# A change to a kernel

A Trainium2 kernel in raw Bass. Each change is traced through the code before it is run; then its result is given, and at the end why.

## The inputs

From the reference program:

~~~python
kernel_name = 'mk_metaformer_d2_conv_nchw128_r2_895375'
~~~

The reference program's inputs, by name, type and shape:

~~~text
x: float32 [8, 64, 112, 112]
L0_conv_wq: float32 [32, 64]
L0_conv_wk: float32 [32, 64]
L0_conv_wv: float32 [32, 64]
L0_conv_wo: float32 [64, 32]
L0_conv_bn_gamma: float32 [64]
L0_conv_bn_beta: float32 [64]
L0_conv_bn_mean: float32 [64]
L0_conv_bn_var: float32 [64]
L0_ffn_router_w: float32 [64, 8]
L0_ffn_router_b: float32 [8]
L0_ffn_expert_w: float32 [8, 64, 64]
L0_ffn_expert_b: float32 [8, 64]
L1_conv_pos: float32 [1, 64, 8, 8]
L1_conv_W_in: float32 [64, 256]
L1_conv_conv_w: float32 [128, 4]
L1_conv_conv_b: float32 [128]
L1_conv_W_xproj: float32 [128, 36]
L1_conv_W_dt: float32 [4, 128]
L1_conv_b_dt: float32 [128]
L1_conv_A_log: float32 [128, 16]
L1_conv_Dp: float32 [128]
L1_conv_W_out: float32 [128, 64]
L1_ffn_gate_w: float32 [32, 64]
L1_ffn_gate_b: float32 [32]
L1_ffn_weight1: float32 [32, 65, 256]
L1_ffn_weight2: float32 [32, 257, 64]
~~~

## The kernel

This version passes the check below. Parts that the changes do not touch are left out, as marked.

~~~python
from contextlib import ExitStack
import concourse.bass as bass
from concourse import mybir
F32 = mybir.dt.float32
BF16 = mybir.dt.bfloat16
U32 = mybir.dt.uint32
ALU = mybir.AluOpType
ACT = mybir.ActivationFunctionType
AX = mybir.AxisListType
P = 128
C = 64
WIN = 7
# ... lines 13 to 15 left out
WS = 8
ST = WS * WS
CONV = 4
NS = 16
RK = 4
DI = 128
EC = 32
HID = 256
TOPK = 8
BANK = 512
# ... lines 26 to 32 left out
RC = 8
# ... lines 34 to 37 left out
def program(nc, x, wq, wk, wv, wo, gamma, beta, mean, var, router_w, router_b, expert_w, expert_b,
            pos, w_in, conv_w, conv_b, w_xproj, w_dt, b_dt, a_log, d_skip, w_out,
            gate_w, gate_b, weight1, weight2, out, x2, x3, logits, tokens):
    B, _, H, W = x.shape
    HW = H * W
    NP = B // 2
    TA = WIN * W
    NWA = W // WIN
    SA = H // WIN
    TB = WS * W
# ... lines 48 to 55 left out
    with ExitStack() as top:
        def sbuf(name, shape, dt=F32, on=top):
            return on.enter_context(nc.sbuf_tensor(name, shape, dt))
        def psum(name, shape, dt=F32, on=top):
            return on.enter_context(nc.psum_tensor(name, shape, dt))
# ... lines 61 to 88 left out
        w_z = sbuf("w_z", [P, 2, DI])
        w_conv = sbuf("w_conv", [P, 2, CONV, DI])
        conv_bias = sbuf("conv_bias", [P, 1])
# ... lines 92 to 94 left out
        w_dt_full = sbuf("w_dt_full", [P, DI])
        dt_bias = sbuf("dt_bias", [P, 1])
        decay = sbuf("decay", [P, 4, 4])
        spread = sbuf("spread", [P, 4, P])
        w_bc = sbuf("w_bc", [P, 4, 2 * NS])
        rows_bc = sbuf("rows_bc", [P, 8, P], BF16)
        fold = sbuf("fold", [P, 32])
        skip = sbuf("skip", [P, P])
# ... lines 103 to 106 left out
        eps_bn = sbuf("eps_bn", [P, 1])
        eps_6 = sbuf("eps_6", [P, 1])
        one_col = sbuf("one_col", [P, 1])
        with ExitStack() as st:
# ... lines 111 to 117 left out
            rest = sbuf("rest", [48, P], on=st)
# ... lines 119 to 253 left out
        def phase_a():
            HALF = SA // SLOTS
            with ExitStack() as st:
                def sb(name, shape, dt=F32):
                    return [sbuf(f"{name}{i}", shape, dt, st) for i in range(SLOTS)]
                xt = sb("a_x", [P, TA])
                sq = sb("a_sq", [P, TA])
# ... lines 261 to 281 left out
                def sems(name, turn=1):
                    return new_sems("a_" + name, SLOTS, turn)
                pads_zero = new_sem("a_pads")
                x_loaded, stored = sems("loaded", 16), sems("stored", 16)
                xc_ready, sq_ready, var_ready, ln_ready, rstd_ready = (sems(n) for n in ("xc", "sq", "var", "ln", "rstd"))
# ... lines 287 to 291 left out
                xc2_ready, sq2_ready, var2_ready, ln2_ready, rstd2_ready, xn_ready = (
# ... lines 293 to 295 left out
                gate_ready, xg_ready, moe_ready = (sems(n, NE) for n in ("gate", "xg", "moe"))
# ... lines 297 to 302 left out
                with nc.Block() as block:
# ... lines 304 to 364 left out
                    def _(dve):
                        v = nc.vector
                        dve.wait_ge(pads_zero, 2 * SLOTS)
                        with dve.Fori(1, NP * HALF + 1) as it:
# ... lines 369 to 406 left out
                            bias = b_router[0:W, :].unsqueeze(1).broadcast_to(shape)
# ... lines 408 to 411 left out
                            def rows(t):
# ... lines 413 to 491 left out
                    def _(pe):
                        mm = nc.tensor.matmul
                        pe.wait_ge(pads_zero, 2 * SLOTS)
                        def strip(dst, weight, src):
                            for a, b in banks(TA):
                                last = mm(dst[:, a:b], weight, src[:, a:b], start=True, stop=True)
                            return last
                        with pe.Fori(1, NP * HALF + 1) as it:
# ... lines 500 to 578 left out
                            for s in range(SLOTS):
                                for n in range(3):
                                    for a, b in banks(TA):
                                        last = mm(pa[s][:, a:b], b_exp3[:, n, :], gt[s][:, a:b], start=False, stop=(n == 2))
                                last.then_inc(acc_ready[s], 1)
# ... lines 584 to 611 stand in the diff
                def ring(name, n):
                    return [sb(f"{name}{i}", [P, TB]) for i in range(n)]
                def sem(name, turn=1):
                    return new_sem("b_" + name, turn)
                def sems(name, n=2, turn=1):
                    return [sem(f"{name}{i}", turn) for i in range(n)]
                xt = sb("x", [P, TB])
                xr = sb("xr", [P, TB])
                sq = sb("sq", [P, TB])
                xc = sb("xc", [P, TB])
                seq = sb("seq", [P, NWB, CONV - 1 + ST])
                resets = sb("resets", [P, NWB])
                x3s = sb("x3s", [P, TB])
                sq2 = sb("sq2", [P, TB])
                xl = sb("xl", [P, TB])
# ... lines 627 to 634 stand in the diff
                bt = ring("bt", 2)
                ct = ring("ct", 2)
                aa = ring("a", RA)
# ... lines 638 to 650 stand in the diff
                high_ready, mid_ready, parts_ready, skip_ready, yz_ready = (
                    sems(n) for n in ("high", "mid", "parts", "skip", "yz"))
# ... lines 653 to 658 stand in the diff
                def win(t):
                    return t[:, 0:TB].rearrange("p (r w c) -> p r w c", r=WS, c=WS)
                def seqs(t):
                    return t[:, 0:TB].rearrange("p (w r c) -> p r w c", r=WS, c=WS)
# ... lines 663 to 665 left out
                def wait_made(eng, core, name, it, kind):
                    w, c = place(core, name, it, kind)
                    eng.wait_ge(made[w], c + 2)
                    return ww[w]
                def wait_moved(eng, core, name, it, kind):
                    w, c = place(core, name, it, kind)
                    eng.wait_ge(moved[w], c + 2)
                def read(core, name, it, kind):
                    return moved[place(core, name, it, kind)[0]]
                def before(i, it, kind):
                    if i:
                        return 0, it, kind
                    return (-1, it, kind) if kind == FIRST else (1, it - 1, MIDDLE)
# ... lines 679 to 688 left out
                with nc.Block() as block:
                    @block.sync
                    def _(sp):
# ... lines 692 to 716 left out
                        sp.wait_ge(x3_stored, 16 * (N + 1))
                        sp.wait_ge(lg_stored, 16 * (N + 1))
                        sp.wait_ge(tok_stored, 32 * (N + 1))
                    @block.gpsimd
                    def _(pool):
                        def tile(t, i, it, kind):
                            s = UNIT * i + t
                            wait_block(pool, "C", t, i, it, kind)
                            pool.wait_ge(h_ready[s % RA], used(it, s, RA) + 1)
# ... lines 726 to 749 stand in the diff
                        turn(N, LAST)
                    @block.scalar
                    def _(act):
                        a = nc.scalar.activation
                        def move(core, name, it, kind, dst, func=ACT.Copy, rows=P, cols=slice(0, TB), **more):
                            w = wait_made(act, core, name, it, kind)
                            a(dst, w[0:rows, cols], func, **more).then_inc(read(core, name, it, kind), 1)
                        def move_spread(core, b, name, it, kind, i, cur):
                            if cur is not None:
                                s = UNIT * i + 12 + b
                                act.wait_ge(a_ready[s % RA], used(cur, s, RA) + 1)
                            move(core, f"{name}dt{b}", it, kind, dts[b][:])
                            if cur is not None:
                                act.wait_ge(b_ready[s % RB], used(cur, s, RB) + 1)
                            move(core, f"{name}du{b}", it, kind, dus[b][:])
                        def move_block(core, name, m, it, kind, i, cur):
                            if cur is not None:
                                s = UNIT * i + 4 * (m - 2) + 3
                                if name[-2:] in ("nB", "B1", "B2", "B3"):
                                    act.wait_ge(b_ready[s % RB], used(cur, s, RB) + 1)
                                else:
                                    act.wait_ge(hc_ready[s % RC], used(cur, s, RC) + 1)
# ... lines 772 to 812 stand in the diff
                            act.wait_ge(tok_stored, 32 * o)
# ... lines 814 to 822 stand in the diff
                                wait_spread(act, "dt", t, *here)
                                act.wait_ge(h_ready[s % RA], used(it, s, RA))
                                a(aa[s % RA][:], dts[t % 4][:], ACT.Exp,
# ... lines 826 to 878 stand in the diff
                        move_spread(-1, 2, "n", 0, FIRST, 0, None)
                        move_block(-1, "nC", 0, 0, FIRST, 0, None)
                        for i in range(2):
                            core(i, 1, FIRST)
                        with act.Fori(2, N) as it:
                            for i in range(2):
                                core(i, it, MIDDLE)
# ... lines 886 to 892 stand in the diff
                        v = nc.vector
                        def inputs(t, i, it, kind):
                            s = UNIT * i + t
                            wait_spread(dve, "du", t, i, it, kind)
                            wait_block(dve, "B", t, i, it, kind)
                            dve.wait_ge(h_ready[(s - RB) % RA], used(it, s - RB, RA) + 1)
                            v.tensor_tensor(bb[s % RB][:], dus[t % 4][:], bt[t // 4 % 2][:], ALU.mult).then_inc(b_ready[s % RB], 1)
                        def scan(s, it):
                            dve.wait_ge(a_ready[s % RA], used(it, s, RA) + 1)
                            dve.wait_ge(b_ready[s % RB], used(it, s, RB) + 1)
                            dve.wait_ge(hc_ready[(s - RA) % RC], used(it, s - RA, RC) + 1)
                            v.tensor_tensor_scan(hh[s % RA][:], aa[s % RA][:], bb[s % RB][:], 0.0,
                                                 ALU.mult, ALU.add).then_inc(h_ready[s % RA], 1)
                        def norm(core, it, kind, o, seq_free):
                            dve.wait_ge(rstd_ready, o + 1)
                            wait_moved(dve, core, "xc", it, kind)
# ... lines 909 to 939 stand in the diff
                            dve.wait_ge(xr_loaded, 16 * o + 16)
                            v.tensor_tensor(win(x3s), seqs(w), win(xr), ALU.add).then_inc(read(core, "out", it, kind), 1)
                        def final_norm(core, it, kind, o):
                            dve.wait_ge(rstd2_ready, o + 1)
# ... lines 944 to 972 stand in the diff
                            for i in range(2):
                                core(i, it, MIDDLE)
                        for i in range(2):
                            core(i, N, LAST)
# ... lines 977 to 981 left out
                    def _(pe):
                        mm = nc.tensor.matmul
                        def product(core, name, it, kind):
                            w, c = place(core, name, it, kind)
                            pe.wait_ge(moved[w], c + 1)
                            return ww[w]
                        def strip(core, name, it, kind, weight, src, rows=slice(0, P)):
                            w = product(core, name, it, kind)
                            for lo, hi in banks(TB):
                                last = mm(w[rows, lo:hi], weight, src[:, lo:hi], start=True, stop=True)
                            last.then_inc(made[place(core, name, it, kind)[0]], 1)
                        def windows(core, name, it, kind, weights, shifts):
                            w = product(core, name, it, kind)
                            for lo, hi in banks(TB):
                                for n, (weight, shift) in enumerate(zip(weights, shifts)):
                                    last = mm(w[:, lo:hi], weight, seq[:, lo // ST:hi // ST, shift:shift + ST],
                                              start=(n == 0), stop=(n == len(weights) - 1))
                            last.then_inc(made[place(core, name, it, kind)[0]], 1)
                        def norm_start(core, it, kind, o):
                            pe.wait_ge(x_loaded, 16 * o + 16)
                            strip(core, "xc", it, kind, center[:], xt)
# ... lines 1003 to 1030 stand in the diff
                                s = UNIT * i + 4 * row + b
                                pe.wait_ge(hc_ready[s % RC], used(it, s, RC) + 1)
# ... lines 1033 to 1039 stand in the diff
                            for i in range(2):
                                pe.wait_ge(yz_ready[i], o + 1)
                            w = product(core, "out", it, kind)
                            for lo, hi in banks(TB):
                                for i in range(2):
                                    last = mm(w[C * i:C * i + C, lo:hi], w_out_t[:], yz[i][:, lo:hi], start=True, stop=True)
                            last.then_inc(made[place(core, "out", it, kind)[0]], 1)
                        def final_norm_start(core, it, kind, o):
                            wait_moved(pe, core, "out", it, kind)
                            strip(core, "xc2", it, kind, center[:], x3s)
                        def final_norm_end(core, it, kind, o):
                            pe.wait_ge(sq2_ready, o + 1)
                            strip(core, "var2", it, kind, average[:], sq2)
                        def final_products(core, it, kind, o):
                            pe.wait_ge(xl_ready, o + 1)
                            strip(core, "lgp", it, kind, w_gate[:], xl, rows=slice(0, 2 * EC))
                            for name, n0, n1 in (("tok0", 0, 4), ("tok1", 4, NCH)):
                                w = product(core, name, it, kind)
                                for n in range(n0, n1):
# ... lines 1059 to 1123 stand in the diff
                        spread_block(-1, 2, "n", 0, FIRST, 0, None)
                        state_block(-1, "nC", 4, 0, FIRST, 0)
                        for i in range(2):
                            core(i, 1, FIRST)
# ... lines 1128 to 1137 left out
        def phase_c():
            IMG = min(4, B)
            R = IMG * EC
            CK = TB if HW // TB % 2 == 0 else TB // 2
            NK = HW // CK
            with ExitStack() as st:
                def sb(name, shape, dt=F32):
                    return sbuf("c_" + name, shape, dt, st)
                def sem(name, turn=0):
                    return new_sem("c_" + name, turn)
# ... lines 1148 to 1161 left out
                rows = sb("rows", [R, TOPK, C])
# ... lines 1163 to 1183 left out
                for tile in range(B // IMG):
# ... lines 1185 to 1190 left out
                    with nc.Block() as block:
# ... lines 1192 to 1283 left out
                        def _(pe):
                            mm = nc.tensor.matmul
# ... lines 1286 to 1342 left out
~~~

## The check

Each version is built for the chip and then run in the instruction-level simulator with its race detector on. The run must end, and the outputs must be finite and agree with the reference within bounds. A version can fail by a data race, a semaphore race, a deadlock, NaN or inf, wrong values, a read of memory that it has not written, or a refusal by the build. The simulator fills memory that was never written with NaN and refuses most reads of bytes that still belong to an earlier tile.

## Change 1, to the kernel above

~~~diff
--- before.py
+++ after.py
@@ -584,28 +584,31 @@
         def phase_b():
             N = NP * SB
             final = ("out", "xc2", "var2", "lgp", "tok0", "tok1")
-            ahead = ("xc", "var", "z", "conv", "pre", "xp", "ndt0", "ndu0", "ndt1", "ndu1", "nB", "ndt2", "ndu2", "nC")
-            core0 = ("dt3", "du3", "B1", "C1", "z", "conv", "B2", "C2", "out", "pre", "xc2", "var2", "xp", "B3", "C3",
+            ahead = ("xc", "var", "conv0", "conv1", "z0", "z1", "pre0", "pre1", "xp0", "xp1",
+                     "ndt0", "ndu0", "ndt1", "ndu1", "nB", "ndt2", "ndu2", "nC")
+            core0 = ("dt3", "du3", "B1", "C1", "out", "B2", "C2", "xc", "xc2", "var", "var2", "B3", "C3",
                      "lgp", "tok0", "tok1", "ndt0", "ndu0", "ndt1", "ndu1", "nB", "ndt2", "ndu2", "nC")
-            core1 = ("dt3", "du3", "xc", "B1", "C1", "var", "z", "conv", "B2", "C2", "pre", "xp", "B3", "C3",
-                     "ndt0", "ndu0", "ndt1", "ndu1", "nB", "ndt2", "ndu2", "nC")
+            core1 = ("dt3", "du3", "B1", "C1", "conv0", "conv1", "z0", "z1", "B2", "C2", "pre0", "pre1", "B3", "C3",
+                     "xp0", "xp1", "ndt0", "ndu0", "ndt1", "ndu1", "nB", "ndt2", "ndu2", "nC")
             whole = [(0, n) for n in core0] + [(1, n) for n in core1]
             first_turn = [(0, n) for n in core0 if n not in final]
-            last_turn = [(0, n) for n in core0] + [(1, n) for n in core1 if n not in ahead] + [(2, n) for n in final]
+            last_turn = ([(0, n) for n in core0 if n not in ("xc", "var")] +
+                         [(1, n) for n in core1 if n not in ahead] + [(2, n) for n in final])
             TURN = len(whole)
-            assert TURN % 2 == 0 and N >= 3
+            NW = 3
+            assert TURN % NW == 0 and N >= 3
             MIDDLE, FIRST, LAST = "middle", "first", "last"
             def place(core, name, it, kind):
                 if core == -1:
                     c = ahead.index(name)
                 elif core == 0 and kind == FIRST:
                     c = len(ahead) + first_turn.index((0, name))
-                elif core >= 1 and kind == LAST:
+                elif kind == LAST:
                     c = len(ahead) - len(final) + TURN * (N - 1) + last_turn.index((core, name))
                 else:
                     c = len(ahead) - len(final) - TURN + whole.index((core, name))
-                    return c % 2, it * (TURN // 2) + c // 2
-                return c % 2, c // 2
+                    return c % NW, it * (TURN // NW) + c // NW
+                return c % NW, c // NW
             with ExitStack() as st:
                 def sb(name, shape, dt=F32):
                     return sbuf("b_" + name, shape, dt, st)
@@ -627,8 +630,12 @@
                 lg = sb("lg", [2 * EC, TB])
                 tok = sb("tok", [P, TB])
                 gate = ring("gate", 2)
+                gate_next = sb("gate_next", [P, TB])
                 yz = ring("yz", 2)
-                u, dt, dtu, t1, t2, rest = (sb(n, [P, TB]) for n in ("u", "dt", "dtu", "t1", "t2", "rest"))
+                u = ring("u", 2)
+                dt = ring("dt", 2)
+                dtu = ring("dtu", 2)
+                rest = sq
                 parts = [sb(f"parts{i}", [P, TB], BF16) for i in range(2)]
                 dts = ring("dts", 4)
                 dus = ring("dus", 4)
@@ -638,13 +645,13 @@
                 bb = ring("b", RB)
                 hh = ring("h", RA)
                 hc = ring("hc", RC)
-                ww = [psum(f"b_w{i}", [P, 2 * BANK], F32, st) for i in range(2)]
-                yy = [psum(f"b_y{i}", [P, 2 * BANK], F32, st) for i in range(2)]
+                ww = [psum(f"b_w{i}", [P, 2 * BANK], F32, st) for i in range(NW)]
+                yy = psum("b_y", [P, 2 * BANK], F32, st)
                 pads_zero = sem("pads", 0)
                 x_loaded, xr_loaded, x3_stored, lg_stored = (sem(n, 16) for n in ("loaded", "xrl", "x3st", "lgst"))
                 tok_stored = sem("tokst", 32)
-                made = sems("made")
-                moved = sems("moved")
+                made = sems("made", NW)
+                moved = sems("moved", NW)
                 sq_ready, rstd_ready, xn_ready, seq_ready = (sem(n) for n in ("sq", "rstd", "xn", "seq"))
                 abs_ready, e_ready, l_ready, dt_ready, dtu_ready, reset_ready = (
                     sems(n) for n in ("abs", "e", "l", "dt", "dtu", "reset"))
@@ -653,6 +660,7 @@
                 a_ready, h_ready = (sems(n, RA, TILES // RA) for n in ("a", "h"))
                 b_ready = sems("b", RB, TILES // RB)
                 hc_ready = sems("hc", RC, TILES // RC)
+                gate1_ready = sem("gate1")
                 folded = sem("fold", 8)
                 sq2_ready, rstd2_ready, xl_ready = (sem(n) for n in ("sq2", "rstd2", "xl"))
                 nc.all_engine_barrier()
@@ -726,24 +734,23 @@
                             if t % 4 == 0:
                                 pool.wait_ge(folded, 8 * it + s // 4 - RC // 4 + 1)
                             nc.gpsimd.tensor_tensor(hc[s % RC][:], hh[s % RA][:], ct[t // 4 % 2][:], ALU.mult).then_inc(hc_ready[s % RC], 1)
-                        def products(i, o, cur):
-                            if cur is not None:
-                                wait_moved(pool, cur[0], "du3", *cur[1:])
+                        def products(i, o):
                             pool.wait_ge(dt_ready[i], o + 1)
-                            nc.gpsimd.tensor_tensor(dtu[:], dt[:], u[:], ALU.mult).then_inc(dtu_ready[i], 1)
+                            nc.gpsimd.tensor_tensor(dtu[i][:], dt[i][:], u[i][:], ALU.mult).then_inc(dtu_ready[i], 1)
                             pool.wait_ge(dtu_ready[i], o + 1)
-                            first = dt[:].rearrange("p (w t) -> p w t", t=ST)[:, :, 0]
+                            first = dt[i][:].rearrange("p (w t) -> p w t", t=ST)[:, :, 0]
                             nc.gpsimd.tensor_tensor(first, first, resets[:], ALU.add).then_inc(reset_ready[i], 1)
                         def turn(it, kind):
                             for i in range(2):
                                 for t in range(UNIT):
                                     tile(t, i, it, kind)
-                                    if t == 9 and not (i and kind == LAST):
-                                        products(1 - i, it + i, (i, it, kind))
+                                    if i and kind != LAST and t in (11, 13):
+                                        products((t - 11) // 2, it + 1)
                         nc.gpsimd.memset(seq[:], 0.0).then_inc(pads_zero, 1)
                         nc.gpsimd.memset(resets[:], RESET).then_inc(pads_zero, 1)
                         pool.wait_ge(pads_zero, 2)
-                        products(0, 1, None)
+                        for i in range(2):
+                            products(i, 1)
                         turn(1, FIRST)
                         with pool.Fori(2, N) as it:
                             turn(it, MIDDLE)
@@ -772,41 +779,46 @@
                             move(core, name, it, kind, (bt if "B" in name else ct)[m % 2][:])
                         def norm_start(core, it, kind, o):
                             act.wait_ge(seq_ready, o)
+                            act.wait_ge(parts_ready[1], o)
                             w = wait_made(act, core, "xc", it, kind)
                             a(sq[:], w[:, 0:TB], ACT.Square).then_inc(sq_ready, 1)
                             a(xc[:], w[:, 0:TB], ACT.Copy).then_inc(read(core, "xc", it, kind), 1)
-                        def norm_end(core, it, kind):
-                            move(core, "var", it, kind, sq[:], ACT.Ln, bias=eps_6[:])
-                            wait_moved(act, core, "var", it, kind)
-                            a(sq[:], sq[:], ACT.Exp, scale=-0.5).then_inc(rstd_ready, 1)
-                        def silus(core, it, kind, i, o):
-                            act.wait_ge(yz_ready[i], o)
-                            move(core, "z", it, kind, gate[i][:], ACT.Silu)
-                            act.wait_ge(skip_ready[1 - i], o + i)
-                            act.wait_ge(dtu_ready[1 - i], o + i)
-                            move(core, "conv", it, kind, u[:], ACT.Silu, bias=conv_bias[:])
-                        def softplus_start(core, it, kind, i, o):
-                            act.wait_ge(dt_ready[1 - i], o + i)
-                            w = wait_made(act, core, "pre", it, kind)
-                            a(t1[:], w[:, 0:TB], ACT.Abs, bias=dt_bias[:]).then_inc(abs_ready[i], 1)
-                            a(t2[:], w[:, 0:TB], ACT.Relu, bias=dt_bias[:]).then_inc(read(core, "pre", it, kind), 1)
-                        def softplus_exp(i, o):
-                            act.wait_ge(abs_ready[i], o + 1)
-                            a(t1[:], t1[:], ACT.Exp, scale=-1.0).then_inc(e_ready[i], 1)
-                        def softplus_ln(i, o):
-                            act.wait_ge(e_ready[i], o + 1)
-                            a(t1[:], t1[:], ACT.Ln, bias=one_col[:]).then_inc(l_ready[i], 1)
-                        def high_part(core, it, kind, i):
-                            w = wait_made(act, core, "xp", it, kind)
-                            a(parts[i][:], w[:, 0:TB], ACT.Copy).then_inc(high_ready[i], 1)
+                        def norm_ends(core, it, kind, names):
+                            steps = {"var": (sq, eps_6, rstd_ready), "var2": (sq2, eps_bn, rstd2_ready)}
+                            for name in names:
+                                move(core, name, it, kind, steps[name][0][:], ACT.Ln, bias=steps[name][1][:])
+                            for name in names:
+                                wait_moved(act, core, name, it, kind)
+                                a(steps[name][0][:], steps[name][0][:], ACT.Exp, scale=-0.5).then_inc(steps[name][2], 1)
+                        def silus(core, it, kind, o):
+                            for i in range(2):
+                                act.wait_ge(skip_ready[i], o)
+                                act.wait_ge(dtu_ready[i], o)
+                                move(core, f"conv{i}", it, kind, u[i][:], ACT.Silu, bias=conv_bias[:])
+                            act.wait_ge(yz_ready[0], o)
+                            move(core, "z0", it, kind, gate[0][:], ACT.Silu)
+                            act.wait_ge(gate1_ready, o)
+                            move(core, "z1", it, kind, gate_next[:], ACT.Silu)
+                        def softplus_start(core, it, kind, o):
+                            for i in range(2):
+                                w = wait_made(act, core, f"pre{i}", it, kind)
+                                a(dtu[i][:], w[:, 0:TB], ACT.Abs, bias=dt_bias[:]).then_inc(abs_ready[i], 1)
+                                a(dt[i][:], w[:, 0:TB], ACT.Relu, bias=dt_bias[:]).then_inc(read(core, f"pre{i}", it, kind), 1)
+                            for i in range(2):
+                                act.wait_ge(abs_ready[i], o + 1)
+                                a(dtu[i][:], dtu[i][:], ACT.Exp, scale=-1.0).then_inc(e_ready[i], 1)
+                        def softplus_end(o):
+                            for i in range(2):
+                                act.wait_ge(e_ready[i], o + 1)
+                                a(dtu[i][:], dtu[i][:], ACT.Ln, bias=one_col[:]).then_inc(l_ready[i], 1)
+                        def high_parts(core, it, kind):
+                            for i in range(2):
+                                w = wait_made(act, core, f"xp{i}", it, kind)
+                                a(parts[i][:], w[:, 0:TB], ACT.Copy).then_inc(high_ready[i], 1)
                         def final_norm_start(core, it, kind):
                             w = wait_made(act, core, "xc2", it, kind)
                             a(sq2[:], w[:, 0:TB], ACT.Square).then_inc(sq2_ready, 1)
                             a(xl[:], w[:, 0:TB], ACT.Copy).then_inc(read(core, "xc2", it, kind), 1)
-                        def final_norm_end(core, it, kind):
-                            move(core, "var2", it, kind, sq2[:], ACT.Ln, bias=eps_bn[:])
-                            wait_moved(act, core, "var2", it, kind)
-                            a(sq2[:], sq2[:], ACT.Exp, scale=-0.5).then_inc(rstd2_ready, 1)
                         def final_moves(core, it, kind, o):
                             act.wait_ge(lg_stored, 16 * o)
                             move(core, "lgp", it, kind, lg[:], ACT.Identity, rows=2 * EC, bias=b_gate[:])
@@ -814,9 +826,9 @@
                             move(core, "tok0", it, kind, tok[:, 0:BANK], cols=slice(0, BANK))
                             move(core, "tok1", it, kind, tok[:, BANK:TB], cols=slice(0, TB - BANK))
                         def core(i, it, kind):
-                            ends = kind == LAST and i == 1
-                            finals = kind != FIRST and i == 0
-                            n, o = 1 - i, it + i
+                            prepares = i == 1 and kind != LAST
+                            norms = i == 0 and kind != LAST
+                            finals = i == 0 and kind != FIRST
                             here = (i, it, kind)
                             for t in range(UNIT):
                                 s = UNIT * i + t
@@ -826,53 +838,49 @@
                                   scale=decay[:, t % 4, t // 4:t // 4 + 1]).then_inc(a_ready[s % RA], 1)
                                 if t == 0:
                                     move_spread(i, 3, "", it, kind, i - 1, it)
-                                    if i and not ends:
-                                        norm_start(i, it, kind, o)
                                 if t == 1:
                                     move_block(i, "B1", 1, it, kind, i, it)
                                 if t == 2:
                                     move_block(i, "C1", 1, it, kind, i, it)
-                                    if i and not ends:
-                                        norm_end(i, it, kind)
-                                if t == 5 and not ends:
-                                    silus(i, it, kind, n, o)
-                                if t == 6:
+                                if t == 7 and prepares:
+                                    silus(*here, it + 1)
+                                if t == 6 + i:
                                     move_block(i, "B2", 2, it, kind, i, it)
                                     move_block(i, "C2", 2, it, kind, i, it)
-                                if t == 8:
-                                    if not ends:
-                                        softplus_start(i, it, kind, n, o)
-                                    if finals:
-                                        final_norm_start(i, it, kind)
-                                    if not ends:
-                                        softplus_exp(n, o)
+                                if t == 7 and norms:
+                                    norm_start(*here, it + 1)
+                                if t == 8 and finals:
+                                    final_norm_start(*here)
+                                if t == 9 and i == 0:
+                                    norm_ends(*here, ["var"] * norms + ["var2"] * finals)
+                                if t == 9 and prepares:
+                                    softplus_start(*here, it + 1)
                                 if t == 9:
-                                    if finals:
-                                        final_norm_end(i, it, kind)
-                                    if not ends:
-                                        softplus_ln(n, o)
-                                        high_part(i, it, kind, n)
                                     move_block(i, "B3", 3, it, kind, i, it)
                                 if t == 10:
                                     move_block(i, "C3", 3, it, kind, i, it)
+                                    if prepares:
+                                        softplus_end(it + 1)
+                                        high_parts(*here)
                                 if t == 12 and finals:
-                                    final_moves(i, it, kind, it - 1)
-                                if t == 13 and not ends:
+                                    final_moves(*here, it - 1)
+                                if kind == LAST and i:
+                                    continue
+                                if t == 13:
                                     move_spread(i, 0, "n", it, kind, i, it)
-                                if t == 14 and not ends:
+                                if t == 14:
                                     move_spread(i, 1, "n", it, kind, i, it)
                                     move_block(i, "nB", 4, it, kind, i, it)
-                                if t == 15 and not ends:
+                                if t == 15:
                                     move_spread(i, 2, "n", it, kind, i, it)
                                     move_block(i, "nC", 4, it, kind, i, it)
                         here = (-1, 0, FIRST)
                         norm_start(*here, 1)
-                        norm_end(*here)
-                        silus(*here, 0, 1)
-                        softplus_start(*here, 0, 1)
-                        softplus_exp(0, 1)
-                        softplus_ln(0, 1)
-                        high_part(*here, 0)
+                        norm_ends(*here, ["var"])
+                        silus(*here, 1)
+                        softplus_start(*here, 1)
+                        softplus_end(1)
+                        high_parts(*here)
                         move_spread(-1, 0, "n", 0, FIRST, 0, None)
                         move_spread(-1, 1, "n", 0, FIRST, 0, None)
                         move_block(-1, "nB", 0, 0, FIRST, 0, None)
@@ -886,7 +894,7 @@
                         for i in range(2):
                             core(i, N, LAST)
                         final_norm_start(2, N, LAST)
-                        final_norm_end(2, N, LAST)
+                        norm_ends(2, N, LAST, ["var2"])
                         final_moves(2, N, LAST, N)
                     @block.vector
                     def _(dve):
@@ -909,31 +917,34 @@
                             v.tensor_tensor(xc[:], xc[:], sq[:], ALU.mult).then_inc(xn_ready, 1)
                             dve.wait_ge(xn_ready, o + 1)
                             if seq_free:
-                                wait_moved(dve, 0, "conv", it, kind)
+                                wait_moved(dve, before(0, it, kind)[0], "z1", *before(0, it, kind)[1:])
                             v.tensor_tensor(seq[:, :, CONV - 1:].rearrange("p w (r c) -> p r w c", c=WS), win(xc),
                                             pos_t[:].rearrange("p (r c) -> p r c", c=WS).unsqueeze(2).broadcast_to([P, WS, NWB, WS]),
                                             ALU.add).then_inc(seq_ready, 1)
                         def steps(i, o, cur):
                             dve.wait_ge(l_ready[i], o + 1)
-                            wait_moved(dve, *cur[0:1], "pre", *cur[1:])
-                            if cur[0] >= 0:
-                                wait_moved(dve, cur[0], "dt3", *cur[1:])
-                                dve.wait_ge(dtu_ready[1 - i], o + i)
-                            v.tensor_tensor(dt[:], t1[:], t2[:], ALU.add).then_inc(dt_ready[i], 1)
+                            wait_moved(dve, cur[0], f"pre{i}", *cur[1:])
+                            v.tensor_tensor(dt[i][:], dt[i][:], dtu[i][:], ALU.add).then_inc(dt_ready[i], 1)
                         def low_parts(i, o, cur):
                             h = slice(C, P)
-                            w = wait_made(dve, cur[0], "xp", *cur[1:])
+                            w = wait_made(dve, cur[0], f"xp{i}", *cur[1:])
                             dve.wait_ge(high_ready[i], o + 1)
                             dve.wait_ge(parts_ready[1 - i], o + i)
-                            v.tensor_tensor(rest[h, :], w[h, 0:TB], parts[i][h, :], ALU.subtract).then_inc(read(cur[0], "xp", *cur[1:]), 1)
-                            wait_moved(dve, cur[0], "xp", *cur[1:])
+                            v.tensor_tensor(rest[h, :], w[h, 0:TB], parts[i][h, :], ALU.subtract).then_inc(read(cur[0], f"xp{i}", *cur[1:]), 1)
+                            wait_moved(dve, cur[0], f"xp{i}", *cur[1:])
                             v.tensor_copy(parts[i][h, :], rest[h, :]).then_inc(mid_ready[i], 1)
                             dve.wait_ge(mid_ready[i], o + 1)
                             q = slice(96, P)
                             v.tensor_tensor(parts[i][q, :], rest[q, :], parts[i][q, :], ALU.subtract).then_inc(parts_ready[i], 1)
-                        def gated(i, it, rows):
+                        def gated(i, o, rows):
                             dve.wait_ge(folded, rows)
-                            v.tensor_tensor(yz[i][:], yy[i][:, 0:TB], gate[i][:], ALU.mult).then_inc(yz_ready[i], 1)
+                            if i:
+                                dve.wait_ge(gate1_ready, o + 1)
+                            v.tensor_tensor(yz[i][:], yy[:, 0:TB], gate[i][:], ALU.mult).then_inc(yz_ready[i], 1)
+                        def gate_over(it, kind):
+                            wait_moved(dve, before(0, it, kind)[0], "z1", *before(0, it, kind)[1:])
+                            dve.wait_ge(yz_ready[1], it)
+                            v.tensor_copy(gate[1][:], gate_next[:]).then_inc(gate1_ready, 1)
                         def residual(core, it, kind, o):
                             w = wait_made(dve, core, "out", it, kind)
                             dve.wait_ge(x3_stored, 16 * o)
@@ -944,29 +955,31 @@
                             wait_moved(dve, core, "xc2", it, kind)
                             v.tensor_tensor(xl[:], xl[:], sq2[:], ALU.mult).then_inc(xl_ready, 1)
                         def core(i, it, kind):
-                            ends = kind == LAST and i == 1
                             finals = kind != FIRST and i == 0
-                            n, o, here = 1 - i, it + i, (i, it, kind)
+                            here = (i, it, kind)
                             for t in range(UNIT):
                                 s = UNIT * i + t
                                 inputs(t, *here)
                                 if not (kind == FIRST and s == 0):
                                     scan(s - 1, it)
-                                if t == 4 and i and not ends:
-                                    norm(*here, o, True)
-                                if t == 5 and not (kind == FIRST and i == 0):
-                                    gated(1 - i, it, 8 * it + 4 * i + 8 - 8)
-                                if t == 7 and finals:
+                                if t == 4 and not (kind == FIRST and i == 0):
+                                    gated(1 - i, it - 1 + i, 8 * it + 4 * i)
+                                if t == 5 and i == 0:
+                                    gate_over(it, kind)
+                                if t == 6 and finals:
                                     residual(*here, it - 1)
-                                if t == 10 and not ends:
-                                    low_parts(n, o, here)
-                                    steps(n, o, here)
+                                if t == 10 and i == 0 and kind != LAST:
+                                    norm(*here, it + 1, True)
                                 if t == 11 and finals:
                                     final_norm(*here, it - 1)
+                                if t in (11, 12) and i and kind != LAST:
+                                    steps(t - 11, it + 1, here)
+                                    low_parts(t - 11, it + 1, here)
                         dve.wait_ge(pads_zero, 2)
                         norm(-1, 0, FIRST, 1, False)
-                        low_parts(0, 1, (-1, 0, FIRST))
-                        steps(0, 1, (-1, 0, FIRST))
+                        for i in range(2):
+                            steps(i, 1, (-1, 0, FIRST))
+                            low_parts(i, 1, (-1, 0, FIRST))
                         for i in range(2):
                             core(i, 1, FIRST)
                         with dve.Fori(2, N) as it:
@@ -1003,28 +1016,32 @@
                         def norm_end(core, it, kind, o):
                             pe.wait_ge(sq_ready, o + 1)
                             strip(core, "var", it, kind, average[:], sq)
-                        def project(core, it, kind, i, o):
+                        def conv(core, it, kind, i, o):
                             pe.wait_ge(seq_ready, o + 1)
-                            windows(core, "z", it, kind, [w_z[:, i, :]], [CONV - 1])
-                            windows(core, "conv", it, kind, [w_conv[:, i, k, :] for k in range(CONV)], range(CONV))
-                        def pre(core, it, kind):
-                            wait_moved(pe, core, "conv", it, kind)
-                            strip(core, "pre", it, kind, w_dt_full[:], u)
-                        def xp(core, it, kind):
-                            strip(core, "xp", it, kind, w_bc[:].rearrange("p a n -> p (a n)"), u)
+                            windows(core, f"conv{i}", it, kind, [w_conv[:, i, k, :] for k in range(CONV)], range(CONV))
+                        def gates(core, it, kind):
+                            for i in range(2):
+                                windows(core, f"z{i}", it, kind, [w_z[:, i, :]], [CONV - 1])
+                        def pres(core, it, kind):
+                            for i in range(2):
+                                wait_moved(pe, core, f"conv{i}", it, kind)
+                                strip(core, f"pre{i}", it, kind, w_dt_full[:], u[i])
+                        def xps(core, it, kind):
+                            for i in range(2):
+                                strip(core, f"xp{i}", it, kind, w_bc[:].rearrange("p a n -> p (a n)"), u[i])
                         def spread_block(core, b, name, it, kind, i, o):
                             if o is not None:
                                 pe.wait_ge(reset_ready[i], o + 1)
-                            strip(core, f"{name}dt{b}", it, kind, spread[:, b, :], dt)
-                            strip(core, f"{name}du{b}", it, kind, spread[:, b, :], dtu)
+                            strip(core, f"{name}dt{b}", it, kind, spread[:, b, :], dt[i])
+                            strip(core, f"{name}du{b}", it, kind, spread[:, b, :], dtu[i])
                         def state_block(core, name, m, it, kind, i, o=None):
                             if o is not None:
                                 pe.wait_ge(parts_ready[i], o + 1)
                             strip(core, name, it, kind, rows_bc[:, m, :], parts[i])
                         def skip_start(i, it):
-                            pe.wait_ge(yz_ready[i], it)
+                            pe.wait_ge(yz_ready[1 - i], it + i)
                             for lo, hi in banks(TB):
-                                last = mm(yy[i][:, lo:hi], skip[:], u[:, lo:hi], start=True, stop=False)
+                                last = mm(yy[:, lo:hi], skip[:], u[i][:, lo:hi], start=True, stop=False)
                             last.then_inc(skip_ready[i], 1)
                         def fold_row(i, it, row):
                             for b in range(4):
@@ -1033,7 +1050,7 @@
                             for lo, hi in banks(TB):
                                 for b in range(4):
                                     s = UNIT * i + 4 * row + b
-                                    last = mm(yy[i][32 * b:32 * b + 32, lo:hi], fold[:], hc[s % RC][:, lo:hi],
+                                    last = mm(yy[32 * b:32 * b + 32, lo:hi], fold[:], hc[s % RC][:, lo:hi],
                                               start=False, stop=(row == 3))
                             last.then_inc(folded, 1)
                         def out(core, it, kind, o):
@@ -1059,65 +1076,72 @@
                                     last = nc.tensor.transpose(w[:, (n - n0) * P:(n - n0 + 1) * P], xl[:, n * P:(n + 1) * P], ident[:])
                                 last.then_inc(made[place(core, name, it, kind)[0]], 1)
                         def core(i, it, kind):
-                            ends = kind == LAST and i == 1
-                            finals = kind != FIRST and i == 0
+                            prepares = i == 1 and kind != LAST
+                            norms = i == 0 and kind != LAST
+                            finals = i == 0 and kind != FIRST
                             n, o, here = 1 - i, it + i, (i, it, kind)
                             for t in range(UNIT):
                                 if t == 0:
-                                    skip_start(i, it)
                                     spread_block(i, 3, "", it, kind, i, None)
-                                    if i and not ends:
-                                        norm_start(*here, o)
                                 if t == 1:
                                     state_block(i, "B1", 1, it, kind, i)
                                 if t == 2:
                                     state_block(i, "C1", 5, it, kind, i)
-                                    if i and not ends:
-                                        norm_end(*here, o)
-                                if t == 3 and not (kind == FIRST and i == 0):
-                                    fold_row(1 - i, it - (1 - i), 3)
-                                if t == 5 and not ends:
-                                    project(*here, n, o)
+                                    if prepares:
+                                        conv(*here, 0, o)
+                                if t == 3:
+                                    if not (kind == FIRST and i == 0):
+                                        fold_row(1 - i, it - (1 - i), 3)
+                                    if prepares:
+                                        conv(*here, 1, o)
+                                        gates(*here)
+                                if t == 5 and finals:
+                                    out(*here, it - 1)
                                 if t == 6:
+                                    skip_start(i, it)
                                     state_block(i, "B2", 2, it, kind, i)
                                     state_block(i, "C2", 6, it, kind, i)
-                                if t == 6 and finals:
-                                    out(*here, it - 1)
+                                    if norms:
+                                        norm_start(*here, it + 1)
                                 if t == 7:
                                     fold_row(i, it, 0)
-                                if t == 8:
-                                    if not ends:
-                                        pre(*here)
                                     if finals:
                                         final_norm_start(*here, it - 1)
-                                if t == 9:
+                                if t == 8:
+                                    if norms:
+                                        norm_end(*here, it + 1)
                                     if finals:
                                         final_norm_end(*here, it - 1)
-                                    if not ends:
-                                        xp(*here)
+                                    if prepares:
+                                        pres(*here)
+                                if t == 9:
                                     state_block(i, "B3", 3, it, kind, i)
                                 if t == 10:
                                     state_block(i, "C3", 7, it, kind, i)
+                                    if prepares:
+                                        xps(*here)
                                 if t == 11:
                                     fold_row(i, it, 1)
-                                if t == 12 and finals:
-                                    final_products(*here, it - 1)
-                                if t == 13 and not ends:
+                                    if finals:
+                                        final_products(*here, it - 1)
+                                if t == 13 and not (kind == LAST and i):
                                     spread_block(i, 0, "n", it, kind, n, o)
-                                if t == 14 and not ends:
+                                if t == 14 and not (kind == LAST and i):
                                     spread_block(i, 1, "n", it, kind, n, None)
                                     state_block(i, "nB", 0, it, kind, n, o)
-                                if t == 15 and not ends:
-                                    spread_block(i, 2, "n", it, kind, n, None)
-                                    state_block(i, "nC", 4, it, kind, n)
                                 if t == 15:
+                                    if not (kind == LAST and i):
+                                        spread_block(i, 2, "n", it, kind, n, None)
+                                        state_block(i, "nC", 4, it, kind, n)
                                     fold_row(i, it, 2)
                         here = (-1, 0, FIRST)
                         norm_start(*here, 1)
                         norm_end(*here, 1)
-                        project(*here, 0, 1)
-                        pre(*here)
-                        xp(*here)
+                        conv(*here, 0, 1)
+                        conv(*here, 1, 1)
+                        gates(*here)
+                        pres(*here)
+                        xps(*here)
                         spread_block(-1, 0, "n", 0, FIRST, 0, 1)
                         spread_block(-1, 1, "n", 0, FIRST, 0, None)
                         state_block(-1, "nB", 0, 0, FIRST, 0, 1)
~~~

### Trace

1. Hunks in order.
- Turn tables: new `ahead`, `core0`, `core1` and `last_turn`. `NW = 3` replaces the parity in `place`. The LAST branch now covers core 0.
- Buffers: adds `gate_next`; `u`, `dt`, `dtu` become rings of two; `t1` and `t2` go; `rest = sq`.
- PSUM and semaphores: three `ww`, one `yy`, three each of `made` and `moved`, and `gate1_ready`.
- Pool: `products` works on `dt[i]`, `dtu[i]`, `u[i]`, after tiles 11 and 13 of core 1.
- ACT: `norm_start`, `norm_ends`, `silus`, `softplus_*` and `high_parts` move in time and in buffer.
- DVE: `steps`, `low_parts`, `gated`, `gate_over` and the core schedule.
- PE: `conv`, `gates`, `pres`, `xps`, `skip_start` on one `yy`, and the core schedule.

2. Does `place` number products in PE order? `core0` has 24 names and `core1` has 24, so TURN = 48 and 48 % 3 = 0. `ahead` has 18, `first_turn` 18. Core 1 at it=1 by the middle formula: 18-6-48+24 = -12, plus 48 = 36, which equals 18+18. LAST starts at 12+48(N-1), where the middle formula would put turn N. PE order in core 0 is dt3 du3 B1 C1 out B2 C2 xc xc2 var var2 B3 C3 lgp tok0 tok1, then the n-names. Core 1 issues dt3 du3 B1 C1 conv0 conv1 z0 z1 B2 C2 pre0 pre1 B3 C3 xp0 xp1, then the n-names. Both equal the lists. FIRST drops the finals; LAST drops xc and var in core 0, matching `norms`. The numbering agrees.

3. PSUM: `ww` takes 3 x 2 banks and `yy` 2, eight in all, the same as before. With TB over 512, each matmul stays in one bank through `banks(TB)`. SBUF: six TB tiles go and seven come. The total cannot be formed, as RA, RB and other lines are left out.

4. Initial values: `wait_ge(made[w], c + 2)` against a product count from 0 shows that a semaphore starts at its turn value, 1 here. `gate1_ready` starts at 1, `folded` at 8.

5. Can the single `yy` be overwritten before it is read? `skip_start(1, it)` waits `yz_ready[0] >= it+1`, which `gated(0, it)` gives after `folded >= 8*it+4`. `skip_start(0, it)` waits `yz_ready[1] >= it`, given by `gated(1, it-1)` after `folded >= 8*it`. For it=1 the value 1 is there already. Row 3 is issued at t=3, the skip at t=6. Reader and writer of the banks alternate under semaphores.

6. Slots in core 1: dt3 0, du3 1, B1 2, C1 0, conv0 1, conv1 2, z0 0, z1 1, B2 2, C2 0, pre0 1, pre1 2, B3 0, C3 1, xp0 2, xp1 0. Does PE lock up at z1? It needs conv0 moved. ACT moves that at t=7 after `skip_ready[0] >= it+1`, already reached in core 0. Reaching t=7 needs scans that need folds only up to row 3, issued before conv1 in PE order. conv1's move waits `skip_ready[1] >= it+1`; PE issues that skip after z1 and it takes no `ww` slot. Its own wait on `yz_ready[0]` is met at DVE t=4. So conv1, z0 and z1 drain, then B2 and C2, and the chain runs on.

7. Rest of core 1. pre0 needs z1 moved, pre1 needs B2 moved. B3 needs C2 moved; C3 and xp0 need pre0 and pre1 moved, which ACT does at t=9 before its B3. xp1 needs B3 moved, same t=9. PE t=13 waits `reset_ready[0] >= it+2`. Pool gives it after tile 11, which needs scan(27) at DVE t=12; `steps(0)` stands at t=11, before it. Pool tile 12 needs `folded >= 8*it+6`, row 1 of core 1, at PE t=11. ACT has issued the Exp of t=12 by then. No cycle is found.

8. Core 0 slots: out 1, B2 2, C2 0, xc 1, xc2 2, var 0, var2 1, B3 2, C3 0. xc needs out moved, by `residual` at DVE t=6, whose scan(5) needs only ACT t=5. var waits for `sq_ready` from ACT t=7; var2 for `sq2_ready` from t=8; C3 for var's move at t=9, before ACT's C3 at t=10. ndt0 needs lgp moved at t=12, and `xl_ready` comes from DVE t=11. This drains too.

9. `rest = sq`: could ACT's next Square hit `low_parts`? ACT waits `parts_ready[1] >= o`. That is raised by the last op that reads `rest` for i=1, and i=1 itself waits `parts_ready[0] >= o+1`. The other way round, DVE's write of `rest` follows `wait_ge(xn_ready, o + 1)`, after the multiply that read `sq`; PE's read of `sq` ended before var was made. The alias is covered.

10. `u[i]`: the overwrite waits for skip and dtu of turn it. xp and pre reads precede the skip on PE, where the Trainium skill's TensorE page says matmuls complete in program order. `dt[i]` and `dtu[i]`: Abs and Relu at core 1 t=9 follow ACT's moves of dt3 and du3 in both cores, so PE's last reads ended. `reset_ready`, waited by PE before ndt0, orders Pool's writes. `steps` waits `l_ready` and pre's move, reading both before Pool overwrites `dtu[i]` after `dt_ready`.

11. Gates: ACT writes `gate_next` after `gate1_ready >= it+1`, that is after `gate_over(it)`. The copy waits for z1's move in the previous core 1 (core -1 at it=1) and `yz_ready[1] >= it`. `gated(1, it-1)` waits `gate1_ready >= it`, and stands before the copy at t=4. `gate[0]` waits `yz_ready[0] >= it+1`, met by DVE t=4. `yz` itself is rewritten only after `residual` waited for out.

12. `seq`: the norm in core 0 t=10 waits for z1's move of the previous core 1, the last reader. `xc` is guarded by `seq_ready >= it+1`. `parts[1]` is rewritten by `high_parts` after C3's move in core 1, its last reader; `parts[0]` ended in core 0. The DVE read of xp in PSUM follows `high_ready`, so ACT and DVE do not meet in the bank. Operands are legal: Pool touches SBUF only, and the VectorE ops take one PSUM input at most.

13. Left-out lines: the sync loop (692 to 716) must deliver x of turn it+1 by core 0 t=6 rather than core 1. If it queued that load behind the token stores, it would hang; this is not visible. The last `gated` call sits in 977 to 981; its second argument now matters, and N would wait `gate1_ready >= N+1`, which is reached.

14. Weighing: the numbering, slots, reuse and reads close on printed lines. The riskiest new access is `rest = sq`, closed by `act.wait_ge(parts_ready[1], o)`. Next is the single `yy`, closed by `pe.wait_ge(yz_ready[1 - i], it + i)`. What remains is a hang from unseen sync order or the tail call, or SBUF space. The forecast is a pass.

Verdict before the run: it passes the check (chance of passing: 77 in 100).

### Result

The version passed the check.

## Why change 1 passed

A near version deadlocked:

~~~text
DeadlockException: Deadlock detected!
simulate(): machine quiescent with 26 timeline(s) still parked — deadlock:
  core 0 I-1400: parked on SemWait { wait: SyncWait { sync_type: semaphore, id: 110, ant_name: Some("b_moved1"), wait_mode: sem_ge_imm, wait_value: Some(890), wait_reg: None }, receive_overhead_ns: 0 }
  core 0 I-1684: parked on SemWait { wait: SyncWait { sync_type: semaphore, id: 144, ant_name: Some("b_h2"), wait_mode: sem_ge_imm, wait_value: Some(451), wait_reg: None }, receive_overhead_ns: 35 }
[cut]
~~~

From that version to this one:

~~~diff
--- before.py
+++ after.py
@@ -604,5 +604,5 @@
                 elif core == 0 and kind == FIRST:
                     c = len(ahead) + first_turn.index((0, name))
-                elif core >= 1 and kind == LAST:
+                elif kind == LAST:
                     c = len(ahead) - len(final) + TURN * (N - 1) + last_turn.index((core, name))
                 else:
~~~

The place most easily broken is the product numbering in the last turn. With `norms = i == 0 and kind != LAST`, core 0 issues neither xc nor var in turn N, so its counts must come from `last_turn`, which drops both. `elif kind == LAST:` does that. The near version's `elif core >= 1 and kind == LAST:` sent core 0 through `whole`, which still reserves both numbers.

Only N = 56 fits the printed 890. Then out has slot 1, c = 885, and its move brings `moved[1]` to 887. The absent xc would be c = 886. var2 is numbered c = 887, so `pe.wait_ge(moved[w], c + 1)` asks for 888, which never comes. The message's `b_moved1` wait of 890 equals c + 2 for lgp (c = 888), so I-1400 is likely a wait for lgp's move in a left-out part; the message names no engine. The `b_h2` wait of 451 is likely a follower of PE's stop.

The deciding rule comes from the code: each number that `place` hands out in a slot needs one product and its moves. In the passing version core 0's last turn runs on without gaps into core 1.

The trace in hindsight. The forecast was right. Step 2 decided it: it compared the lists with PE order and noted "LAST drops xc and var in core 0, matching `norms`", which the near version's `last_turn` also does, but its `place` does not use that table for core 0; the branch itself is noted in step 1, "The LAST branch now covers core 0". Steps 5 to 12 close the single `yy`, the alias `rest = sq` and the gate reuse on printed waits. Step 13 rested on left-out lines, the sync loop and the tail `gated` call, and step 3 could not form the SBUF total; the result settles these doubts for the build and the simulator only. A chip run is not run.

To carry over. When a change makes the last turn skip products whose semaphore counts come from a position table, check that every core skipping some takes its numbers from the shortened table, and compute the next wait in the skipped slot.
